# Four-layer graph network stack with top-p attention in two steps

A Trainium2 kernel in Tile, and a series of changes to it. Each change is traced through the code, then its result is given.

The kernel runs a mean-aggregation layer, two attention steps with a top-p cut, and two further graph layers. Rows go in 128-row tiles; TensorE forms products, those with `kS` and those with `adjt`, except its product with `adjn`, using an operand split into two F32R parts, VectorE finds the cut, ScalarE does exponentials and copies, and Pool queues gather and scatter rows. In `run_step` three tiles are in flight, with work hung on column chunks g; the gathers at `4 + k // 2` reach g = 7, so NLC is at least 8, `KEPT // NLC` covers all 16 kept columns only when NLC divides 16, and since N = 8192 would need 224 KiB for `xh`, `x1` and `kS` alone, N = 4096, NT = 32 and NLC = 8. Rows whose cut is not settled cheaply are listed in `list_d` and redone by `put_off` jobs, generators advanced twice per tile, and then by `left_over`. Tile derives the ordering from each tile's readers and writers, and a slot passes on once all accessors of its earlier tile are done.

## The inputs

The reference program's inputs, by name, type and shape:

~~~text
x: float32 [4096, 256]
adj: float32 [4096, 4096]
L0_gnn_W: float32 [512, 256]
L0_gnn_b: float32 [256]
L1_gnn_W1: float32 [64, 256]
L1_gnn_W2: float32 [64, 64]
L1_gnn_W3: float32 [64, 256]
L1_gnn_U1: float32 [2, 256, 256]
L1_gnn_U2: float32 [2, 256, 256]
L1_gnn_ln_g: float32 [256]
L1_gnn_ln_b: float32 [256]
L2_gnn_weight: float32 [513, 256]
L2_gnn_bias: float32 [256]
L3_gnn_W: float32 [256, 256]
L3_gnn_b: float32 [256]
~~~

## The kernel

This version passes the check below.

~~~python
import math
from contextlib import ExitStack
import numpy as np
import concourse.bass as bass
import concourse.tile as tile
from concourse import mybir
from concourse.masks import make_identity
from concourse._compat import with_exitstack
F32 = mybir.dt.float32
I32 = mybir.dt.int32
U8 = mybir.dt.uint8
F32R = mybir.dt.float32r
AF = mybir.ActivationFunctionType
ALU = mybir.AluOpType
AX = mybir.AxisListType
PSUM = bass.MemoryType.PSUM
DRAM = bass.MemoryType.DRAM
P = 128
D = 256
DA = 64
STEPS = 2
TOP_P = 0.9
LN_EPS = 1e-5
UPPER = -4096
BITS_HI = 0x3F800001
ALL_BITS = 30
NG = 16
PROBES = 5
LATER = (1, 4)
KEPT = 16
MATCHES_LATER = 3
MATCHES = 1
PAD = 8 * MATCHES_LATER
AIM = 0.65
TINY = 1e-18
@with_exitstack
def gnn_stack(ctx, tc, x, adjt, adjn, w0, b0, w1, w2t, w3t, u1t, u2t, ln_g, ln_b, w2, b2, w3, b3, out):
    nc = tc.nc
    N = x.shape[0]
    NT = N // P
    LC = min(512, N)
    NLC = N // LC
    JP = min(8, NT)
    NJP = NT // JP
    J0 = min(4, NT)
    BITS_LO = int(np.array(0.09 / N, np.float32).view(np.int32))
    const = ctx.enter_context(tc.tile_pool(name="const", bufs=1))
    xpool = ctx.enter_context(tc.tile_pool(name="xpool", bufs=1))
    hpool = ctx.enter_context(tc.tile_pool(name="hpool", bufs=1))
    work = ctx.enter_context(tc.tile_pool(name="work", bufs=2))
    dram = ctx.enter_context(tc.tile_pool(name="dram", bufs=1, space=DRAM))
    ps_two = ctx.enter_context(tc.tile_pool(name="ps_two", bufs=1, space=PSUM))
    ps_acc = ctx.enter_context(tc.tile_pool(name="ps_acc", bufs=1, space=PSUM))
    ps_tr = ctx.enter_context(tc.tile_pool(name="ps_tr", bufs=2, space=PSUM))
    ps_lg = ctx.enter_context(tc.tile_pool(name="ps_lg", bufs=2, space=PSUM))
    mm_bank = ps_two.tile([P, 2, D], F32, name="mm_bank")
    acc_bank = ps_two.tile([P, 2, D], F32, name="acc_bank")
    turns = {"mm": 0, "acc": 0}
    def half(bank):
        turns[bank] ^= 1
        return (mm_bank if bank == "mm" else acc_bank)[:, turns[bank], :]
    def load_bcast(pool, src, name):
        t = pool.tile([P, src.shape[0]], F32, name=name)
        nc.scalar.dma_start(t, src[None, :].to_broadcast([P, src.shape[0]]))
        return t
    keys = ExitStack()
    kS = keys.enter_context(tc.tile_pool(name="keys", bufs=1)).tile([P, N], F32R, name="kS")
    ident = const.tile([P, P], F32, name="ident")
    make_identity(nc, ident)
    ones_col = const.tile([P, 1], F32, name="ones_col")
    nc.vector.memset(ones_col, 1.0)
    mhalf = const.tile([P, 1], F32, name="mhalf")
    nc.vector.memset(mhalf, -0.5)
    rs = const.tile([P, NT], F32, name="rs")
    dinv = const.tile([P, NT], F32, name="dinv")
    nef = const.tile([P, NT], F32, name="nef")
    wq_sb = const.tile([P, 2, 2 * DA], F32, name="wq_sb")
    w3t_sb = const.tile([P, 2, 2 * DA], F32, name="w3t_sb")
    x1_d = dram.tile([N, D], F32, name="x1_d")
    x1b_d = dram.tile([N, D], F32, name="x1b_d")
    x2_d = dram.tile([N + P, D], F32, name="x2_d")
    x3_d = dram.tile([N, D], F32, name="x3_d")
    xa_d = dram.tile([N + P, D], F32, name="xa_d")
    xf_d = dram.tile([N, D], F32, name="xf_d")
    list_d = [dram.tile([N + P, 1], I32, name=f"list{n}_d") for n in range(STEPS)]
    h_d = dram.tile([N + P, D], F32, name="h_d")
    k_d = dram.tile([N + P, P], F32, name="k_d")
    def rows(t, it):
        return t[it * P : (it + 1) * P, :]
    def all_rows(t):
        return t.rearrange("(t p) d -> p t d", p=P)
    def load_w(pool, src, name):
        t = pool.tile([P, src.shape[0] // P, src.shape[1]], F32, name=name)
        nc.scalar.dma_start(t, src.rearrange("(c p) o -> p c o", p=P))
        return t
    def adj_piece(pool, src, it, c, tag, jp=JP, bufs=4):
        t = pool.tile([P, jp, P], F32R, tag=tag, name=f"{tag}_{it}_{c}", bufs=bufs)
        nc.gpsimd.dma_start(t, src[it, :, c * jp : (c + 1) * jp, :])
        return t
    def split(up, dst, src):
        nc.vector.tensor_scalar(up, src.bitcast(I32), UPPER, None, op0=ALU.bitwise_and)
        nc.scalar.copy(dst[:, :, :D], up.bitcast(F32))
        nc.vector.tensor_sub(dst[:, :, D:], src, up.bitcast(F32))
    def load_halves(scratch, src, queue):
        xh = hpool.tile([P, NT, 2 * D], F32R, tag="H", name="xh")
        W = J0 * D
        for c in range(NT // J0):
            s = slice(c * J0, (c + 1) * J0)
            t, up = (scratch[:, k * W : (k + 1) * W].rearrange("p (j d) -> p j d", d=D) for k in (c % 2, 2 + c % 2))
            if queue is None:
                t = src[:, s, :]
            else:
                queue.dma_start(t, all_rows(src)[:, s, :])
            split(up.bitcast(I32), xh[:, s, :], t)
        return xh
    def adj_matmul(pool, acc, it, halves, jp, each=None):
        for c in range(NT // jp):
            a = adj_piece(pool, adjt, it, c, "adjt", jp)
            for j in range(jp):
                jt = c * jp + j
                nc.tensor.matmul(acc, a[:, j, :], halves(jt), start=(jt == 0), stop=(jt == NT - 1))
            if each is not None:
                each(c, a)
    def transposed(*srcs):
        n = 2 * len(srcs)
        ps = ps_tr.tile([P, 4, P], F32, tag="tr", name="tr")
        for s, src in enumerate(srcs):
            for c in range(2):
                nc.tensor.transpose(ps[:, 2 * s + c, :], src[:, c * P : (c + 1) * P], ident)
        t = work.tile([P, 4, P], F32, tag="xt", name="xt")
        nc.scalar.copy(t[:, :n, :], ps[:, :n, :])
        return t
    def ln_stats(t):
        st = work.tile([P, 6], F32, tag="bn6", name="bn6")
        nc.vector.bn_stats(st, t)
        mv = work.tile([P, 2], F32, tag="bn2", name="bn2")
        nc.vector.bn_aggr(mv, st)
        ve = work.tile([P, 1], F32, tag="ve", name="ve")
        nc.vector.tensor_scalar(ve, mv[:, 1:2], LN_EPS, None, op0=ALU.add)
        r = work.tile([P, 1], F32, tag="rstd", name="rstd")
        nc.gpsimd.tensor_tensor(r, ve, mhalf, op=ALU.pow)
        return mv, r
    def ln_apply(dst, t, stats):
        mv, r = stats
        nc.vector.tensor_scalar(dst, t, mv[:, 0:1], r, op0=ALU.subtract, op1=ALU.mult)
    def upper(ps):
        up = work.tile([P, P], I32, tag="upk", name="upk", bufs=1)
        nc.vector.tensor_scalar(up, ps.bitcast(I32), UPPER, None, op0=ALU.bitwise_and)
        return up.bitcast(F32)
    def make_keys(xt, dst):
        ps = half("mm")
        for c in range(2):
            nc.tensor.matmul(ps[:, :P], w3t_sb[:, c, :], xt[:, c, :], start=(c == 0), stop=(c == 1))
        up = upper(ps[:, :P])
        nc.scalar.copy(dst[:DA, :], up[:DA, :])
        nc.vector.tensor_sub(dst[DA:, :], ps[DA:, :P], up[DA:, :])
    with tc.tile_pool(name="l0", bufs=1) as l0, tc.tile_pool(name="l0w", bufs=2) as l0w:
        x0h = load_halves(l0.tile([P, 4 * J0 * D], F32, name="scratch"), x, nc.scalar)
        w0_sb = load_w(l0, w0, "w0_sb")
        lb_sb = load_bcast(l0, ln_b, "lb_sb")
        b0_sb = load_bcast(l0, b0, "b0_sb")
        w1_sb = l0.tile([DA, D], F32, name="w1_sb")
        nc.scalar.dma_start(w1_sb, w1)
        w2t_sb = l0.tile([DA, DA], F32, name="w2t_sb")
        nc.scalar.dma_start(w2t_sb, w2t)
        for c in range(2):
            ps = half("mm")
            nc.tensor.matmul(ps[:, :DA], w1_sb[:, c * P : (c + 1) * P], w2t_sb, start=True, stop=True)
            for h in range(2):
                nc.scalar.copy(wq_sb[:, c, h * DA : (h + 1) * DA], ps[:, :DA])
        for h in range(2):
            nc.scalar.dma_start(w3t_sb[:, :, h * DA : (h + 1) * DA], w3t.rearrange("(c p) o -> p c o", p=P))
        x1 = xpool.tile([P, NT, D], F32, tag="X", name="x1")
        def l0_main(it):
            acc = ps_acc.tile([P, 512], F32, tag=("acc", "nef")[it % 2], name="acc")
            W = J0 * P
            sums = l0w.tile([P, W], F32, tag="sums", name="sums")
            def partial(c, a):
                a = a.bitcast(F32).rearrange("p j i -> p (j i)")
                for k in range(0, JP * P, W):
                    if c == 0 and k == W:
                        nc.vector.tensor_add(sums, a[:, :W], a[:, W : 2 * W])
                    elif c > 0:
                        nc.vector.tensor_add(sums, sums, a[:, k : k + W])
                if c + 1 == NJP:
                    for k in (W // 2, W // 4):
                        nc.vector.tensor_add(sums[:, :k], sums[:, :k], sums[:, k : 2 * k])
            adj_matmul(l0w, acc, it, lambda jt: x0h[:, jt, :], JP, partial)
            return acc, sums
        def l0_degrees(it, sums):
            pd = half("acc")
            nc.tensor.matmul(pd[:, 0:1], sums[:, :P], ones_col, start=True, stop=True)
            deg = pd[:, 0:1]
            rd = work.tile([P, 1], F32, tag="rdeg", name="rdeg")
            nc.vector.tensor_scalar(rd, deg, 1.0, None, op0=ALU.max)
            nc.vector.reciprocal(rd, rd)
            d1 = work.tile([P, 1], F32, tag="deg1", name="deg1")
            nc.vector.tensor_scalar(d1, deg, 1.0, None, op0=ALU.add)
            nc.vector.reciprocal(rs[:, it : it + 1], d1)
            nc.gpsimd.tensor_tensor(dinv[:, it : it + 1], d1, mhalf, op=ALU.pow)
            return rd
        def l0_agg(acc, rd):
            agg = l0w.tile([P, D], F32, tag="agg", name="agg")
            nc.scalar.activation(agg, acc[:, :D], AF.Copy, scale=rd)
            nc.vector.scalar_tensor_tensor(agg, acc[:, D:], rd, agg, op0=ALU.mult, op1=ALU.add)
            return agg
        def l0_end(it, agg):
            xi = l0w.tile([P, D], F32, tag="x0i", name="x0i")
            nc.scalar.dma_start(xi, rows(x, it))
            xt = transposed(xi, agg)
            ps = half("mm")
            for c in range(4):
                nc.tensor.matmul(ps, xt[:, c, :], w0_sb[:, c, :], start=(c == 0), stop=(c == 3))
            t = l0w.tile([P, D], F32, tag="t", name="t")
            nc.vector.tensor_add(t, ps, b0_sb)
            nc.vector.scalar_tensor_tensor(t, t, 0.0, xi, op0=ALU.max, op1=ALU.add)
            ln_apply(x1[:, it, :], t, ln_stats(t))
            x1b = l0w.tile([P, D], F32, tag="x1b", name="x1b")
            nc.vector.tensor_add(x1b, x1[:, it, :], lb_sb)
            nc.sync.dma_start(rows(x1_d, it), x1[:, it, :])
            nc.sync.dma_start(rows(x1b_d, it), x1b)
        def l0_keys(it):
            make_keys(transposed(x1[:, it, :]), kS[:, it * P : (it + 1) * P])
        acc = None
        for it in range(NT + 2):
            if 1 <= it <= NT:
                agg = l0_agg(acc, l0_degrees(it - 1, sums))
            if it < NT:
                acc, sums = l0_main(it)
            if it >= 2:
                l0_keys(it - 2)
            if 1 <= it <= NT:
                l0_end(it - 1, agg)
    with tc.tile_pool(name="l1", bufs=1, reuse_waits="tile") as l1:
        cur = {"late": False, "n": 0}
        ones_sq = l1.tile([P, P], F32, name="ones_sq")
        nc.vector.memset(ones_sq, 1.0)
        before = l1.tile([P, P], F32, name="before")
        nc.gpsimd.affine_select(before, ones_sq, pattern=[[1, P]], compare_op=ALU.is_gt, fill=0.0, base=0,
                                channel_multiplier=-1)
        ident_r = l1.tile([P, P], F32R, name="ident_r")
        nc.vector.tensor_copy(ident_r, ident)
        upto = l1.tile([P, PAD], F32, name="upto")
        nc.gpsimd.iota(upto, pattern=[[1, PAD]], base=0, channel_multiplier=0, allow_small_or_imprecise_dtypes=True)
        spare = l1.tile([P, 1], F32, name="spare")
        nc.gpsimd.iota(spare, pattern=[[0, 1]], base=N, channel_multiplier=1, allow_small_or_imprecise_dtypes=True)
        spare0 = l1.tile([P, 1], F32, name="spare0")
        nc.vector.memset(spare0, 0.0)
        blank = l1.tile([P, NT], I32, name="blank")
        nc.gpsimd.iota(blank, pattern=[[0, NT]], base=N, channel_multiplier=1)
        for t in list_d:
            nc.sync.dma_start(t[:N, :].rearrange("(k p) o -> p (k o)", p=P), blank)
        def load_u(n):
            for name, src in (("u1", u1t), ("u2", u2t)):
                t = l1.tile([P, 2, D], F32, tag=name, name=name)
                nc.scalar.dma_start(t, src[n].rearrange("(c p) o -> p c o", p=P))
                cur[name] = t
        def query(xi):
            xt = transposed(xi)
            ps = half("mm")
            for c in range(2):
                nc.tensor.matmul(ps[:, :P], wq_sb[:, c, :], xt[:, c, :], start=(c == 0), stop=(c == 1))
            up = upper(ps[:, :P])
            q = [work.tile([P, P], F32R, tag=f"q{k}", name=f"q{k}") for k in range(2)]
            nc.scalar.copy(q[0], up)
            nc.vector.tensor_sub(q[1], ps[:, :P], up)
            return q
        def first_queries(src):
            qs = []
            for i in range(2):
                t = work.tile([P, D], F32, tag="h", name="xq")
                nc.sync.dma_start(t, rows(src, i))
                qs.append(query(t))
            return qs
        def logits_chunk(l, q, c):
            s = slice(c * LC, (c + 1) * LC)
            pl = ps_lg.tile([P, 512], F32, tag="lg", name="lg")
            for k in range(2):
                nc.tensor.matmul(pl[:, :LC], q[k], kS[:, s], start=(k == 0), stop=(k == 1))
            nc.scalar.copy(l[:, s], pl[:, :LC])
        def logits_in(l):
            nc.vector.memset(l[:, N:], -1.0)
            return l
        def small(tag, w=1, dt=F32, bufs=2):
            if cur["late"]:
                return cur["lw"].tile([P, w], dt, tag=tag, name=f"{tag}_l", bufs=2 if w == 1 else 1)
            return work.tile([P, w], dt, tag=tag, name=tag, bufs=bufs)
        GW = max(N // NG, 8)
        ngr = N // GW
        def groups(src, dst, ngr=ngr):
            for g in range(ngr):
                nc.vector.max(dst[:, 8 * g : 8 * g + 8], src[:, g * GW : (g + 1) * GW])
        NQ = 4
        QW = N // NQ
        spare_row = l1.tile([P, 4 * QW], U8, name="spare_row")
        no_e = spare_row[:, 4 * P : 4 * P + QW]
        def sparse(st):
            return cur["n"] == 0 and st["tile"] is not None
        def exp_rows(st):
            e = st["e"][:, :N]
            st["z"] = z = small("z")
            if sparse(st):
                zq = small("zq", NQ)
                for c in range(NQ):
                    nc.scalar.activation(no_e, e[:, c * QW : (c + 1) * QW], AF.Exp, bias=st["m"], scale=1.0,
                                         accum_out=zq[:, c : c + 1])
                nc.vector.tensor_reduce(z, zq, axis=AX.X, op=ALU.add)
            else:
                nc.scalar.activation(e, e, AF.Exp, bias=st["m"], scale=1.0, accum_out=z)
            st["thr"] = small("thr")
            nc.vector.tensor_scalar(st["thr"], z, TOP_P, None, op0=ALU.mult)
        def peak_groups(st):
            st["cand"] = cand = small("cand", 8 * ngr)
            groups(st["e"], cand)
            st["m"] = m = small("m")
            nc.vector.tensor_reduce(m, cand, axis=AX.X, op=ALU.max)
            nc.vector.tensor_scalar(m, m, -1.0, None, op0=ALU.mult)
            st["base"] = None
        def peak(st):
            st["m"] = m = small("m")
            nc.vector.tensor_reduce(m, st["e"][:, :N], axis=AX.X, op=ALU.max)
            nc.vector.tensor_scalar(m, m, -1.0, None, op0=ALU.mult)
        def bracket(st):
            e, thr = st["e"][:, :N], st["thr"]
            lo, hi, pr = small("lo", 2, I32), small("hi", 2, I32), small("pr", 2, I32)
            mass = {id(t): t[:, 1:2].bitcast(F32) for t in (lo, hi, pr)}
            junk = spare_row
            nc.vector.memset(lo[:, 0:1], BITS_LO)
            nc.vector.tensor_copy(mass[id(lo)], st["z"])
            nc.vector.memset(hi[:, 0:1], BITS_HI)
            nc.vector.memset(mass[id(hi)], 0.0)
            for k in range(PROBES):
                if k == 0:
                    nc.vector.memset(pr[:, 0:1], (BITS_LO + BITS_HI) // 2)
                else:
                    a, b, c = small("pa"), small("pb"), small("pc")
                    nc.vector.tensor_sub(a, mass[id(hi)], thr)
                    nc.vector.tensor_sub(b, mass[id(lo)], mass[id(hi)])
                    nc.vector.tensor_sub(c, lo[:, 0:1], hi[:, 0:1])
                    nc.vector.reciprocal(b, b)
                    nc.vector.scalar_tensor_tensor(a, a, -AIM, b, op0=ALU.mult, op1=ALU.mult)
                    nc.vector.tensor_scalar(a, a, 0.05, None, op0=ALU.max)
                    nc.vector.scalar_tensor_tensor(a, a, 0.95, c, op0=ALU.min, op1=ALU.mult)
                    nc.vector.tensor_add(pr[:, 0:1], a, hi[:, 0:1])
                nc.vector.scalar_tensor_tensor(junk, e, pr[:, 0:1].bitcast(F32), e, op0=ALU.is_ge, op1=ALU.mult,
                                               accum_out=mass[id(pr)])
                f = small("pf", 1, I32)
                nc.vector.tensor_tensor(f, mass[id(pr)], thr, op=ALU.is_ge)
                nc.vector.copy_predicated(lo, f.to_broadcast([P, 2]), pr)
                f = small("pf", 1, I32)
                nc.vector.tensor_tensor(f, mass[id(pr)], thr, op=ALU.is_lt)
                nc.vector.copy_predicated(hi, f.to_broadcast([P, 2]), pr)
                yield
            st["base"] = mass[id(hi)]
            st["cand"] = cand = small("cand", 8 * ngr)
            for c in range(NQ):
                part = spare_row.bitcast(F32)[:, :QW]
                q = slice(c * QW, (c + 1) * QW)
                nc.vector.scalar_tensor_tensor(part, e[:, q], hi[:, 0:1].bitcast(F32), e[:, q], op0=ALU.is_lt, op1=ALU.mult)
                groups(part, cand[:, c * 8 * ngr // NQ : (c + 1) * 8 * ngr // NQ], ngr // NQ)
                yield
        def tops(st, rounds):
            cand = st["cand"]
            W = 8 * rounds
            st["top"] = top = small("top", W + 1)
            nc.vector.tensor_reduce(top[:, W:], cand.rearrange("p (g k) -> p g k", k=8)[:, :, 7], axis=AX.X, op=ALU.max)
            if sparse(st):
                st["at"] = small("cols", W, mybir.dt.uint32)
            for r in range(rounds):
                t8 = top[:, 8 * r : 8 * r + 8]
                nc.vector.max(t8, cand)
                if sparse(st):
                    nc.vector.max_index(st["at"][:, 8 * r : 8 * r + 8], t8, st["e"][:, :N])
                if r + 1 < rounds:
                    nc.vector.match_replace(cand, t8, cand, -3e38)
        def pick(st, rounds):
            top, thr, base = st["top"], st["thr"], st["base"]
            W = 8 * rounds
            cs = small("cs", W + 1)
            if base is None:
                nc.vector.memset(cs[:, 0:1], 0.0)
                te = small("te", W + 1)
                nc.scalar.activation(te, top, AF.Exp, bias=st["m"], scale=1.0)
            else:
                nc.vector.tensor_copy(cs[:, 0:1], base)
                te = top
            nc.vector.memset(cs[:, W:], 3e38)
            nc.vector.tensor_tensor_scan(cs[:, 1:W], te[:, : W - 1], te[:, : W - 1], cs[:, 0:1], op0=ALU.add, op1=ALU.max)
            under, part = small("under", W), small("part", W)
            count = small("count")
            nc.vector.tensor_scalar(under, cs[:, :W], thr, 0.0, op0=ALU.is_lt, op1=ALU.add, accum_out=count)
            nc.vector.scalar_tensor_tensor(part, cs[:, 1:], thr, under, op0=ALU.is_ge, op1=ALU.mult)
            st["t"] = t = small("t_thr")
            nc.vector.scalar_tensor_tensor(part, part, 1.0, te[:, :W], op0=ALU.mult, op1=ALU.mult, accum_out=t)
            st["left"] = left = small("left")
            nc.vector.tensor_scalar(part, te[:, :W], t, 0.0, op0=ALU.is_ge, op1=ALU.add, accum_out=left)
            nc.vector.tensor_sub(left, left, count)
            st["bad"] = bad = small("bad")
            nc.vector.tensor_tensor(bad, te[:, W - 1 : W], te[:, W:], op=ALU.max)
            nc.vector.tensor_tensor(bad, bad, t, op=ALU.is_ge)
            most = 0.0 if sparse(st) else 8.0 * (MATCHES if base is None else MATCHES_LATER)
            nc.vector.scalar_tensor_tensor(bad, left, most, bad, op0=ALU.is_gt, op1=ALU.max)
            if sparse(st):
                same = small("same")
                for r in range(8, W, 8):
                    nc.vector.tensor_tensor(same, top[:, r - 1 : r], top[:, r : r + 1], op=ALU.is_equal)
                    nc.vector.tensor_tensor(bad, bad, same, op=ALU.max)
                st["w"] = w = small("w", W)
                kept = small("kept")
                nc.vector.scalar_tensor_tensor(w, te[:, :W], t, te[:, :W], op0=ALU.is_ge, op1=ALU.mult, accum_out=kept)
                whole(st, kept)
        def whole(st, kept):
            nc.vector.tensor_scalar(kept, kept, 1e-12, None, op0=ALU.max)
            st["sc"] = sc = small("sc")
            nc.vector.reciprocal(sc, kept)
        def flag(st):
            pb = half("mm")
            later = st.get("later")
            if later is None:
                nc.tensor.matmul(pb[:1, 0:1], st["bad"], ones_col, start=True, stop=True)
                st["nb"] = small("nbad", 1, I32)[:1, :]
                nc.scalar.copy(st["nb"], pb[:1, :1])
                return
            nc.tensor.matmul(pb[:, 0:1], ones_sq, st["bad"], start=True, stop=True)
            nc.tensor.matmul(pb[:, 1:2], before, st["bad"], start=True, stop=True)
            sofar, slot = small("sofar"), small("slot")
            nc.vector.tensor_add(sofar, later["base"], pb[:, 0:1])
            at, ids = small("at", 1, I32), small("ids", 1, I32)
            nc.vector.scalar_tensor_tensor(slot, pb[:, 1:2], later["base"], spare, op0=ALU.add, op1=ALU.subtract)
            nc.vector.scalar_tensor_tensor(at, slot, st["bad"], spare, op0=ALU.mult, op1=ALU.add)
            nc.vector.tensor_scalar(ids, spare, float(st["tile"] * P - N), None, op0=ALU.add)
            later["base"] = sofar
            nc.gpsimd.indirect_dma_start(
                out=list_d[cur["n"]], out_offset=bass.IndirectOffsetOnAxis(ap=at[:, 0:1], axis=0), in_=ids, in_offset=None)
        def bit_by_bit(st):
            e, thr, t = st["e"][:, :N], st["thr"], st["t"]
            h, fl, room = small("mass"), small("flip", 1, I32), small("room")
            s = spare_row
            ti = t.bitcast(I32)
            nc.vector.memset(ti, 1 << (ALL_BITS - 1))
            for b in range(ALL_BITS - 1, -1, -1):
                nc.vector.scalar_tensor_tensor(s, e, t, e, op0=ALU.is_ge, op1=ALU.mult, accum_out=h)
                nc.vector.tensor_scalar(fl, h, thr, float(1 << b), op0=ALU.is_lt, op1=ALU.mult)
                nc.vector.scalar_tensor_tensor(ti, fl, (1 << b) >> 1, ti, op0=ALU.bitwise_or, op1=ALU.bitwise_xor)
            nc.vector.scalar_tensor_tensor(s, e, t, e, op0=ALU.is_gt, op1=ALU.mult, accum_out=h)
            nc.vector.tensor_sub(room, h, thr)
            nc.vector.reciprocal(h, t)
            nc.vector.tensor_mul(room, room, h)
            nc.vector.tensor_scalar(s, e, t, 0.0, op0=ALU.is_equal, op1=ALU.add, accum_out=h)
            nc.vector.tensor_add(room, room, h)
            nc.vector.tensor_scalar(room, room, -TINY, None, op0=ALU.mult)
            for c in range(NQ):
                eh = e[:, c * QW : (c + 1) * QW]
                s = spare_row.bitcast(F32)[:, :QW]
                nc.vector.tensor_scalar(s, eh, t, TINY, op0=ALU.is_equal, op1=ALU.mult)
                nc.vector.tensor_tensor_scan(s, s, ones_col.to_broadcast([P, QW]), room, op0=ALU.add, op1=ALU.min)
                nc.vector.tensor_copy(room, s[:, QW - 1 :])
                nc.vector.scalar_tensor_tensor(s, eh, t, s, op0=ALU.subtract, op1=ALU.add)
                nc.vector.scalar_tensor_tensor(eh, s, 0.0, eh, op0=ALU.is_gt, op1=ALU.mult)
            nc.vector.memset(t, 1e-37)
            nc.vector.memset(st["left"], 0.0)
        def settle(st, loop=False):
            e, t, left = st["e"], st["t"], st["left"]
            if loop:
                bit_by_bit(st)
            elif st.get("later") is None:
                v = nc.vector.value_load(st["nb"][0:1, 0:1])
                with tc.If(v > 0):
                    bit_by_bit(st)
            M = 8 * (MATCHES if st["base"] is None else MATCHES_LATER)
            if not loop:
                go, no, match = small("go", PAD)[:, :M], small("no", PAD)[:, :M], small("match", PAD)[:, :M]
                nc.vector.tensor_scalar(go, upto[:, :M], left, None, op0=ALU.is_lt)
                nc.vector.tensor_scalar(no, go, -1.0, None, op0=ALU.add)
                nc.vector.scalar_tensor_tensor(match, go, t, no, op0=ALU.mult, op1=ALU.add)
                for k in range(0, M, 8):
                    nc.vector.match_replace(st["e"], match[:, k : k + 8], st["e"], 0.0)
                    yield
            kq = small("kq", NQ)
            for c in range(NQ):
                q = slice(c * QW, (c + 1) * QW)
                nc.vector.scalar_tensor_tensor(e[:, q], e[:, q], t, e[:, q], op0=ALU.is_ge, op1=ALU.mult,
                                               accum_out=kq[:, c : c + 1])
            kept = small("kept")
            nc.vector.tensor_reduce(kept, kq, axis=AX.X, op=ALU.add)
            whole(st, kept)
        def gather(st, k):
            st["G"][k] = g = cur["w"].tile([P, D], F32, tag="G", name="G", bufs=8)
            nc.gpsimd.indirect_dma_start(
                out=g, out_offset=None, in_=x1_d, in_offset=bass.IndirectOffsetOnAxis(ap=st["at"][:, k : k + 1], axis=0))
        GP = LC // P
        def neighbours(n, i, g, acc_r, pn, xf):
            JA = 2 * GP if n == 0 else GP
            if g * GP % JA == 0:
                cur["a"] = adj_piece(cur["w"], adjt, i, g * GP // JA, "adjq", JA, cur["adj_bufs"])
                if pn is not None:
                    cur["b"] = adj_piece(cur["w"], adjn, i, g * GP // JA, "adjn", JA, 2)
            for j in range(GP):
                jt = g * GP + j
                nc.tensor.matmul(acc_r, cur["a"][:, jt % JA, :], xf[:, jt, :], start=(jt == 0), stop=False)
            if g + 1 == NLC:
                nc.tensor.matmul(acc_r, ident_r, xf[:, i, :], start=False, stop=True)
            if pn is not None:
                for j in range(GP):
                    jt = g * GP + j
                    nc.tensor.matmul(pn[:, :P], cur["a"][:, jt % JA, :], cur["b"][:, jt % JA, :], start=(jt == 0),
                                     stop=(jt == NT - 1))
        def r_acc():
            return ps_acc.tile([P, 512], F32, tag="acc", name="acc_r", bufs=1)
        def r_end(i, acc_r, pn):
            xf_new = work.tile([P, D], F32, tag="xf_new", name="xf_new", bufs=1)
            nc.scalar.activation(xf_new, acc_r[:, :D], AF.Copy, scale=rs[:, i : i + 1])
            nc.vector.scalar_tensor_tensor(xf_new, acc_r[:, D:], rs[:, i : i + 1], xf_new, op0=ALU.mult, op1=ALU.add)
            if pn is not None:
                junk = spare_row.bitcast(F32)[:, :P]
                nc.vector.scalar_tensor_tensor(junk, pn[:, :P], 1.0, ident, op0=ALU.mult, op1=ALU.mult,
                                               accum_out=nef[:, i : i + 1])
            nc.sync.dma_start(rows(xf_d, i), xf_new)
        def r_ahead(i):
            acc_r = r_acc()
            for g in range(NLC):
                neighbours(0, i, g, acc_r, None, cur["next"])
            r_end(i, acc_r, None)
        def pieces(n, st, nxt, ops, with_r=True):
            G = GP
            few = st is not None and sparse(st)
            if st is not None:
                e = st["e"]
                acc_a = half("acc")
                if "xf" not in st:
                    fetch(n, st)
            with_r = with_r and nxt is not None
            if with_r:
                i = nxt["tile"]
                acc_r, pn = r_acc(), None
                if n == 0:
                    pn = ps_acc.tile([P, 512], F32, tag="nef", name="nef_ps", bufs=1)
            ats = {}
            def turn(g):
                ps = ps_tr.tile([P, 4, P], F32, tag="tr", name="at_ps")
                for j in range(G):
                    nc.tensor.transpose(ps[:, j, :], e[:, (g * G + j) * P : (g * G + j + 1) * P], ident)
                at = cur["w"].tile([P, G, P], F32, tag="at", name="at", bufs=1 + n)
                ats[g] = at
                nc.scalar.copy(at[:, :G, :], ps[:, :G, :])
            if st is not None and not few:
                turn(0)
            for g in range(NLC):
                if nxt is not None:
                    logits_chunk(nxt["e"], nxt["q"], g)
                if few:
                    per = KEPT // NLC
                    for k in range(g * per, (g + 1) * per):
                        dg = cur["w"].tile([P, P], F32, tag="dg", name="dg", bufs=3)
                        nc.scalar.activation(dg, ident, AF.Copy, scale=st["w"][:, k : k + 1])
                        nc.tensor.matmul(acc_a, dg, st["G"][k], start=(k == 0), stop=(k == KEPT - 1))
                        if k + 8 < KEPT:
                            gather(st, k + 8)
                elif st is not None:
                    if g + 1 < NLC:
                        turn(g + 1)
                    for j in range(G):
                        jt = g * G + j
                        nc.tensor.matmul(acc_a, ats[g][:, j, :], cur["xa"][:, jt, :], start=(jt == 0),
                                         stop=(jt == NT - 1))
                if with_r and st is not None:
                    neighbours(n, i, g, acc_r, pn, cur["xf"])
                for f in ops.get(g, ()):
                    f()
            if with_r and st is None:
                for g in range(NLC):
                    neighbours(n, i, g, acc_r, pn, cur["xf"])
            if st is not None:
                xa_new = work.tile([P, D], F32, tag="xa_new", name="xa_new", bufs=1)
                nc.scalar.activation(xa_new, acc_a, AF.Copy, scale=st["sc"])
                if n + 1 < STEPS:
                    put(xa_d, st, xa_new)
                st["xa"] = xa_new
            if with_r:
                r_end(i, acc_r, pn)
        def put(dst, st, t):
            if st["tile"] is None:
                nc.gpsimd.indirect_dma_start(
                    out=dst, out_offset=bass.IndirectOffsetOnAxis(ap=st["to"][:, 0:1], axis=0), in_=t, in_offset=None)
            else:
                nc.sync.dma_start(rows(dst, st["tile"]), t)
        def fetch(n, st):
            i = st["tile"]
            for key, src in (("xf", xf_d), ("res", h_d if n else x1_d), ("x1", x1b_d)):
                if n == 0 and (key == "x1" or key == "res" and i is not None):
                    continue
                if i is None:
                    st[key] = gathered(src, st, key)
                else:
                    st[key] = work.tile([P, D], F32, tag=key, name=key, bufs=1)
                    nc.sync.dma_start(st[key], rows(src, i))
            if n == 0 and i is not None:
                st["res"] = cur["xa"][:, i, :]
        def gathered(src, st, tag):
            t = work.tile([P, D], F32, tag=tag, name=tag, bufs=1)
            nc.gpsimd.indirect_dma_start(
                out=t, out_offset=None, in_=src[:N, :], in_offset=bass.IndirectOffsetOnAxis(ap=st["from"][:, 0:1], axis=0))
            return t
        def mix(n, st):
            xt = transposed(st["xf"], st["xa"])
            ps = half("mm")
            for c in range(4):
                u = cur["u1" if c < 2 else "u2"]
                nc.tensor.matmul(ps, xt[:, c, :], u[:, c % 2, :], start=(c == 0), stop=(c == 3))
            h = work.tile([P, D], F32, tag="h", name="h")
            nc.vector.tensor_add(h, ps, st["res"])
            if n + 1 < STEPS:
                put(h_d, st, h)
                ps = half("mm")
                for c in range(2):
                    nc.tensor.matmul(ps[:, :P], xt[:, 2 + c, :], w3t_sb[:, c, :], start=(c == 0), stop=(c == 1))
                up = upper(ps[:, :P])
                kt = work.tile([P, P], F32, tag="kt", name="kt", bufs=1)
                nc.scalar.copy(kt[:, :DA], up[:, :DA])
                nc.vector.tensor_sub(kt[:, DA:], ps[:, DA:P], up[:, DA:])
                put(k_d, st, kt)
            return h
        def after(n, st):
            def s1():
                st["h"] = mix(n, st)
            def s2():
                h = st["h"]
                mv, r = ln_stats(h)
                nc.vector.scalar_tensor_tensor(h, h, mv[:, 0:1], cur["g"], op0=ALU.subtract, op1=ALU.mult)
                nc.vector.scalar_tensor_tensor(h, h, r, st["x1"], op0=ALU.mult, op1=ALU.add)
                ln_apply(h, h, ln_stats(h))
                put(x2_d, st, h)
            return [s1] if n + 1 < STEPS else [s1, s2]
        def take_up(n, slots, e):
            st = {"tile": None, "e": logits_in(e)}
            st["to"] = to = small("to", 1, I32)
            nc.sync.dma_start(to, list_d[n][slots, :])
            st["from"] = fr = small("from", 1, I32)
            nc.vector.tensor_scalar(fr, to, float(N - 1), None, op0=ALU.min)
            q = query(gathered(xa_d if n else x1_d, st, "xf_new"))
            for c in range(NLC):
                logits_chunk(e, q, c)
            return st
        def put_off(n, k, e, later):
            base = work.tile([P, 1], F32, tag="base", name="base", bufs=2)
            nc.vector.tensor_scalar(base, later["base"], float((k + 1) * P), None, op0=ALU.max)
            later["base"] = base
            st = take_up(n, slice(k * P, (k + 1) * P), e)
            yield st
            peak(st)
            exp_rows(st)
            yield
            yield from bracket(st)
            tops(st, 8)
            pick(st, 8)
            flag(st)
            yield
            yield from settle(st)
        def left_over(n, e, later):
            count = work.tile([P, 1], I32, tag="count_l", name="count_l", bufs=1)
            nc.vector.tensor_scalar(count, later["base"], float(P - 1 - LATER[n] * P), 0.0, op0=ALU.add, op1=ALU.max)
            nc.vector.tensor_scalar(count, count, P.bit_length() - 1, None, op0=ALU.arith_shift_right)
            v = nc.values_load(count[0:1, 0:1], min_val=0, max_val=NT - LATER[n])
            with tc.For_i(0, v, 1) as k:
                cur["late"] = True
                st = take_up(n, bass.ds(k * P + LATER[n] * P, P), e)
                peak(st)
                exp_rows(st)
                st["t"], st["left"], st["base"] = small("t_thr"), small("left"), None
                for _ in settle(st, True):
                    pass
                pieces(n, st, None, {})
                for f in after(n, st):
                    f()
                cur["late"] = False
        def run_step(n, es):
            later = {"base": spare0}
            tiles = {}
            last = []
            jobs = []
            def advance(job):
                cur["late"] = True
                st = next(job["stages"], "end")
                cur["late"] = False
                if st == "end":
                    return True
                if st is not None:
                    job["st"] = st
                return False
            def finish(job, last):
                while not advance(job):
                    pass
                ops = {}
                for k, fs in enumerate(last):
                    ops[k + 1] = fs
                cur["late"] = True
                pieces(n, job["st"], None, ops)
                cur["late"] = False
                return [[f] for f in after(n, job["st"])]
            starts = {min((k + 1) * NT // LATER[n] - 1, NT - 2): k for k in range(LATER[n])}
            for i in range(-2, NT):
                st = tiles.pop(i, None)
                cd = tiles.get(i + 1)
                nxt = None
                if i + 2 < NT:
                    q = cur["qs"][i + 2] if i < 0 else query(cur["xa"][:, i + 2, :])
                    nxt = {"tile": i + 2, "q": q, "e": logits_in(es[i % 2]), "later": later, "G": {}}
                    tiles[i + 2] = nxt
                ops = {}
                def at(g, f, *args):
                    ops.setdefault(g, []).append(lambda: f(*args))
                for g, fs in zip((1, 2), last):
                    for f in fs:
                        at(g, f)
                if cd is not None:
                    peak_groups(cd)
                    at(1, exp_rows, cd)
                for job in jobs:
                    at(1, advance, job)
                if cd is not None:
                    rounds = 8 if n else KEPT // 8
                    at(2, tops, cd, rounds)
                    at(2, pick, cd, rounds)
                    at(4, flag, cd)
                    if n == 0:
                        for k in range(8):
                            at(4 + k // 2, gather, cd, k)
                    else:
                        at(5, lambda cd: [None for _ in settle(cd)], cd)
                for job in jobs:
                    at(6, advance, job)
                if i + 1 == NT and n == 0:
                    cur["next"] = load_halves(es[1 - NT % 2], xf_d, nc.sync)
                pieces(n, st, nxt, ops, n == 0 or i >= 0)
                last = [[f] for f in after(n, st)] if st is not None else []
                if i in starts:
                    k = starts[i]
                    if len(jobs) > (i == NT - 2):
                        last = finish(jobs.pop(0), last)
                    e = es[NT % 2] if k + 1 == LATER[n] else es[2]
                    jobs.append({"stages": put_off(n, k, e, later)})
            if n == 0:
                for fs in last:
                    for f in fs:
                        f()
                last = []
                cur["late"] = True
                fetch(n, jobs[0]["st"])
                cur["late"] = False
                for i in range(2):
                    r_ahead(i)
            for job in jobs:
                last = finish(job, last)
            for fs in last:
                for f in fs:
                    f()
            left_over(n, es[NT % 2], later)
        for n in range(STEPS):
            cur["n"] = n
            with tc.tile_pool(name=f"step{n}", bufs=2, reuse_waits="tile") as cur["w"], \
                    tc.tile_pool(name=f"late{n}", bufs=1, reuse_waits="tile") as cur["lw"]:
                es = [cur["w"].tile([P, N + PAD], F32, tag=f"e{k}", name="e", bufs=1) for k in range(2 + n)]
                cur["adj_bufs"] = 3 if n else 2
                if n == 0:
                    cur["xa"] = x1
                    cur["qs"] = [query(x1[:, i, :]) for i in range(2)]
                    cur["xf"] = load_halves(es[1], x1, None)
                else:
                    cur["g"] = load_bcast(cur["lw"], ln_g, "g_sb")
                    cur["qs"] = first_queries(xa_d)
                    k_rows = es[1][:, :N].rearrange("p (t d) -> p t d", d=P)
                    for c in range(NLC):
                        s = slice(c * GP, (c + 1) * GP)
                        nc.sync.dma_start(k_rows[:, s, :], all_rows(k_d[:N, :])[:, s, :])
                        ps = ps_tr.tile([P, 4, P], F32, tag="tr", name="kt_ps")
                        for j in range(GP):
                            nc.tensor.transpose(ps[:, j, :], k_rows[:, c * GP + j, :], ident)
                        k = kS[:, c * LC : (c + 1) * LC].rearrange("p (j d) -> p j d", d=P)
                        (nc.vector.tensor_copy if c % 2 else nc.scalar.copy)(k, ps[:, :GP, :])
                    cur["xf"] = cur.pop("next")
                    cur["xa"] = xa = xpool.tile([P, NT, D], F32, tag="X", name="xa")
                    for c in range(NJP):
                        s = slice(c * JP, (c + 1) * JP)
                        nc.scalar.dma_start(xa[:, s, :], all_rows(xa_d[:N, :])[:, s, :])
                load_u(n)
                run_step(n, es)
    keys.close()
    with tc.tile_pool(name="l23", bufs=1, reuse_waits="tile") as l23:
        w2_sb = load_w(l23, w2[: 2 * D, :], "w2_sb")
        w2e_sb = load_bcast(l23, w2[2 * D, :], "w2e_sb")
        b2_sb = load_bcast(l23, b2, "b2_sb")
        w3_sb = load_w(l23, w3, "w3_sb")
        b3_sb = load_bcast(l23, b3, "b3_sb")
        x2h = load_halves(l23.tile([P, 4 * J0 * D], F32, name="scratch"), x2_d[:N, :], nc.sync)
        yh = [pool.tile([P, NT // 2, 2 * D], F32R, tag="X", name=f"yh{k}") for k, pool in enumerate((xpool, l23))]
        dinv2 = l23.tile([P, NT], F32, name="dinv2")
        nc.vector.tensor_mul(dinv2, dinv, dinv)
        def main(it, halves):
            acc = ps_acc.tile([P, 512], F32, tag=("acc", "nef")[it % 2], name="acc")
            adj_matmul(l23, acc, it, halves, JP)
            return acc
        def l2_end(it, acc):
            nn = l23.tile([P, D], F32, tag="agg", name="agg", bufs=2)
            nc.scalar.copy(nn, acc[:, :D])
            nc.vector.tensor_add(nn, nn, acc[:, D:])
            xi = l23.tile([P, D], F32, tag="res", name="x2i", bufs=2)
            nc.sync.dma_start(xi, rows(x2_d, it))
            xt = transposed(xi, nn)
            ps = half("mm")
            for c in range(4):
                nc.tensor.matmul(ps, xt[:, c, :], w2_sb[:, c, :], start=(c == 0), stop=(c == 3))
            nc.vector.tensor_add(xi, xi, b2_sb)
            t = l23.tile([P, D], F32, tag="t", name="t", bufs=2)
            nc.vector.scalar_tensor_tensor(t, w2e_sb, nef[:, it : it + 1], ps, op0=ALU.mult, op1=ALU.add)
            nc.vector.tensor_add(t, t, xi)
            x3 = l23.tile([P, D], F32, tag="h", name="x3", bufs=2)
            ln_apply(x3, t, ln_stats(t))
            nc.sync.dma_start(rows(x3_d, it), x3)
            y = l23.tile([P, 1, D], F32, tag="y", name="y", bufs=2)
            nc.vector.tensor_scalar(y[:, 0, :], x3, dinv[:, it : it + 1], None, op0=ALU.mult)
            up = l23.tile([P, 1, D], I32, tag="up", name="up", bufs=2)
            split(up, yh[2 * it // NT][:, it % (NT // 2), None, :], y)
        def l3_end(it, acc):
            x3 = l23.tile([P, D], F32, tag="res", name="x3i", bufs=2)
            nc.sync.dma_start(x3, rows(x3_d, it))
            a = l23.tile([P, D], F32, tag="agg", name="agg", bufs=2)
            nc.scalar.activation(a, acc[:, :D], AF.Copy, scale=dinv[:, it : it + 1])
            nc.vector.scalar_tensor_tensor(a, acc[:, D:], dinv[:, it : it + 1], a, op0=ALU.mult, op1=ALU.add)
            nc.vector.scalar_tensor_tensor(a, x3, dinv2[:, it : it + 1], a, op0=ALU.mult, op1=ALU.add)
            xt = transposed(a)
            ps = half("mm")
            for c in range(2):
                nc.tensor.matmul(ps, xt[:, c, :], w3_sb[:, c, :], start=(c == 0), stop=(c == 1))
            t = l23.tile([P, D], F32, tag="t", name="t", bufs=2)
            nc.vector.tensor_add(t, ps, b3_sb)
            nc.vector.scalar_tensor_tensor(t, t, 0.0, x3, op0=ALU.max, op1=ALU.add)
            o = l23.tile([P, D], F32, tag="h", name="o", bufs=2)
            ln_apply(o, t, ln_stats(t))
            nc.sync.dma_start(rows(out, it), o)
        for halves, end in ((lambda jt: x2h[:, jt, :], l2_end), (lambda jt: yh[2 * jt // NT][:, jt % (NT // 2), :], l3_end)):
            acc = None
            for it in range(NT):
                new = main(it, halves)
                if acc is not None:
                    end(it - 1, acc)
                acc = new
            end(NT - 1, acc)
def kernel(x, adj, L0_gnn_W, L0_gnn_b, L1_gnn_W1, L1_gnn_W2, L1_gnn_W3, L1_gnn_U1, L1_gnn_U2,
           L1_gnn_ln_g, L1_gnn_ln_b, L2_gnn_weight, L2_gnn_bias, L3_gnn_W, L3_gnn_b):
    import concourse.bacc as bacc
    from concourse.bass_utils import run_bass_kernel_spmd
    x = np.asarray(x)[::-1]
    adj = np.asarray(adj)[::-1, ::-1]
    n = adj.shape[0]
    blocks = adj.reshape(n // P, P, n // P, P)
    ins = {
        "x": x,
        "adjt": blocks.transpose(0, 3, 2, 1),
        "adjn": blocks.transpose(2, 1, 0, 3),
        "w0": L0_gnn_W,
        "b0": L0_gnn_b,
        "w1": L1_gnn_W1,
        "w2t": np.asarray(L1_gnn_W2).T,
        "w3t": np.asarray(L1_gnn_W3).T,
        "u1t": np.asarray(L1_gnn_U1).transpose(0, 2, 1),
        "u2t": np.asarray(L1_gnn_U2).transpose(0, 2, 1),
        "ln_g": L1_gnn_ln_g,
        "ln_b": L1_gnn_ln_b,
        "w2": L2_gnn_weight,
        "b2": L2_gnn_bias,
        "w3": L3_gnn_W,
        "b3": L3_gnn_b,
    }
    nc = bacc.Bacc("TRN2", target_bir_lowering=False, num_devices=1)
    arrays, args = {}, []
    for name, a in ins.items():
        a = np.ascontiguousarray(a)
        arrays[f"in_{name}"] = a
        args.append(nc.dram_tensor(f"in_{name}", a.shape, mybir.dt.from_np(a.dtype), kind="ExternalInput").ap())
    out = nc.dram_tensor("out", (n, D), F32, kind="ExternalOutput").ap()
    with tile.TileContext(nc) as tc:
        gnn_stack(tc, *args, out)
    r = run_bass_kernel_spmd(nc, [arrays], core_ids=[0])
    return r.results[0]["out"][::-1]
~~~

## The check

Each version is built for the chip and then run in the instruction-level simulator with its race detector on. The run must end, and the outputs must be finite and agree with the reference within bounds. A version can fail by a data race (a PSUM bank conflict among them), a semaphore race, a deadlock, NaN or inf, wrong values, a read of memory that it has not written, or a refusal by the build. The simulator fills memory that was never written with NaN and refuses most reads of bytes that still belong to an earlier tile. Tile gives a tile its slot at its first write; tiles of one tag take their slots in the order in which the code first writes them, while other ready work may be reordered; a deadlock over slots is found when the kernel is built.

## Change 1, to the kernel above

~~~diff
--- before.py
+++ after.py
@@ -540,7 +540,7 @@
                 ps = ps_tr.tile([P, 4, P], F32, tag="tr", name="at_ps")
                 for j in range(G):
                     nc.tensor.transpose(ps[:, j, :], e[:, (g * G + j) * P : (g * G + j + 1) * P], ident)
-                at = cur["w"].tile([P, G, P], F32, tag="at", name="at", bufs=1 + n)
+                at = cur["w"].tile([P, G, P], F32, tag="at", name="at", bufs=2)
                 ats[g] = at
                 nc.scalar.copy(at[:, :G, :], ps[:, :G, :])
             if st is not None and not few:
~~~

The change gives the transposed-row tile `at` in `turn` two slots in both steps, where step 0 had one and step 1 had two. Two things are to be checked: whether the `step0` pool has room in SBUF for a second `at` slot beside its other tiles, and whether the matmuls reading `ats[g]` are finished before a later `turn` copies into the same slot.

With N = 4096 the pools open before `step0` take, padded to 32 bytes per tile, const 3008, xpool 32768, hpool 65536, keys 16384, work 20448 and `l1` 10016: 148160 bytes per partition. The Trainium skill's page "SBUF — State Buffer" gives 208 KiB usable, 212992 bytes, so at most 64832 remain. `step0` holds two `e` tiles (32960), `adjq`, `adjn` and `G` (8192 each), `dg` (1536) and now two `at` slots of 2048: 63168. That fits and leaves at most 1664.

The pool `late0` opens beside it. Its tiles, among them `cand` 512, `top` and `cs` 288 each, `under` and `part` 256 each, and the two-slot [P, 1] scalars, come to 3232. It cannot be placed.

In the loop, `turn(g + 1)` precedes the four matmuls on `ats[g]`. With two slots, the copy for chunk g + 2 waits for those four matmuls, which read only chunk g and `cur["xa"]`. The slot order holds; the missing room in `late0` decides, and the build stops there.

Verdict: the build refuses it.

Result: the version was refused by the build.

~~~text
ValueError: Not enough space for pool "late0" with 3.15625 kb per partition, max_allocated=0 in MemoryType.SB. There was 1.46875 kb per partition left
  Pool allocated at kernel.py:761
  line 882, in kernel: gnn_stack(tc, *args, out)
~~~

## Change 2, to the kernel above

~~~diff
--- before.py
+++ after.py
@@ -386,7 +386,7 @@
                 te = top
             nc.vector.memset(cs[:, W:], 3e38)
             nc.vector.tensor_tensor_scan(cs[:, 1:W], te[:, : W - 1], te[:, : W - 1], cs[:, 0:1], op0=ALU.add, op1=ALU.max)
-            under, part = small("under", W), small("part", W)
+            under, part = small("under", W, bufs=1), small("part", W, bufs=1)
             count = small("count")
             nc.vector.tensor_scalar(under, cs[:, :W], thr, 0.0, op0=ALU.is_lt, op1=ALU.add, accum_out=count)
             nc.vector.scalar_tensor_tensor(part, cs[:, 1:], thr, under, op0=ALU.is_ge, op1=ALU.mult)
@@ -425,11 +425,14 @@
             nc.tensor.matmul(pb[:, 1:2], before, st["bad"], start=True, stop=True)
             sofar, slot = small("sofar"), small("slot")
             nc.vector.tensor_add(sofar, later["base"], pb[:, 0:1])
-            at, ids = small("at", 1, I32), small("ids", 1, I32)
+            at, ids = small("at", 1, I32, 4), small("ids", 1, I32, 4)
             nc.vector.scalar_tensor_tensor(slot, pb[:, 1:2], later["base"], spare, op0=ALU.add, op1=ALU.subtract)
             nc.vector.scalar_tensor_tensor(at, slot, st["bad"], spare, op0=ALU.mult, op1=ALU.add)
             nc.vector.tensor_scalar(ids, spare, float(st["tile"] * P - N), None, op0=ALU.add)
             later["base"] = sofar
+            if st["tile"] == NT - 1:
+                st["to"] = to = small("to_last", 1, I32, 1)
+                nc.vector.scalar_tensor_tensor(to, st["bad"], float(P), ids, op0=ALU.mult, op1=ALU.add)
             nc.gpsimd.indirect_dma_start(
                 out=list_d[cur["n"]], out_offset=bass.IndirectOffsetOnAxis(ap=at[:, 0:1], axis=0), in_=ids, in_offset=None)
         def bit_by_bit(st):
~~~

The change gives `under` and `part` one slot in `work`, gives `at` and `ids` four, and has `flag` compute an index `to_last` into `st["to"]` for the last tile. Two things are to be checked: whether all uses of `under` and `part` end before the next `pick` rewrites their slots, and whether `put` and its callers still choose the right destination rows once that tile carries `st["to"]`.

In `pick`, one VectorE `tensor_scalar` writes `under` and the next `scalar_tensor_tensor` reads it into `part`. `part` is then rewritten twice, while accumulating `t` and then `left`. Both are local names, and `whole` receives `kept`. All accessors lie in one call on VectorE and take their inputs from that call or, for `thr`, from the earlier `exp_rows`, so the next call's first write waits only for work that needs nothing from a later call. The two tags give back 512 bytes per partition; `at` and `ids` take 128 more and `to_last` 32, so `work` shrinks by 352.

`put` chooses by `st["tile"] is None`. The state that gains `to_last` has tile NT - 1 = 31, so its rows still go to `rows(dst, st["tile"])`. The states with tile None come from `take_up`, which fills its own "to" from `list_d`. The new value is `ids`, 3968 + p, plus 128 for a bad row, written once per step into its slot. The scatter into `list_d` keeps `at` and `ids`, and the added line writes neither. Both destinations stay right.

Verdict: it passes the check.

Result: the version passed the check.

## Change 3, to the kernel above

~~~diff
--- before.py
+++ after.py
@@ -551,7 +551,7 @@
                 if few:
                     per = KEPT // NLC
                     for k in range(g * per, (g + 1) * per):
-                        dg = cur["w"].tile([P, P], F32, tag="dg", name="dg", bufs=3)
+                        dg = cur["w"].tile([P, P], F32, tag="dg", name="dg", bufs=4)
                         nc.scalar.activation(dg, ident, AF.Copy, scale=st["w"][:, k : k + 1])
                         nc.tensor.matmul(acc_a, dg, st["G"][k], start=(k == 0), stop=(k == KEPT - 1))
                         if k + 8 < KEPT:
@@ -599,7 +599,7 @@
         def gathered(src, st, tag):
             t = work.tile([P, D], F32, tag=tag, name=tag, bufs=1)
             nc.gpsimd.indirect_dma_start(
-                out=t, out_offset=None, in_=src[:N, :], in_offset=bass.IndirectOffsetOnAxis(ap=st["from"][:, 0:1], axis=0))
+                out=t, out_offset=None, in_=src, in_offset=bass.IndirectOffsetOnAxis(ap=st["from"][:, 0:1], axis=0))
             return t
         def mix(n, st):
             xt = transposed(st["xf"], st["xa"])
~~~

The change gives the diagonal tile `dg` four slots, where it had three, and passes `gathered` the whole of `src` as the indirect source in place of `src[:N, :]`. Two things are to be checked: whether every row that `st["from"]` selects lies among rows of `src` already written and ordered before the read, and whether the `step0` pool has room for the fourth `dg` slot.

`take_up` sets `st["from"]` with `float(N - 1)` and `op0=ALU.min`, so each index lies in 0 to 4095. `xf_d`, `x1_d` and `x1b_d` have N rows, so for them `src` and `src[:N, :]` name the same bytes. `xa_d` and `h_d` have N + P rows; the extra 128 receive scatters for unused list entries and lie above every clamped index. The wider view still overlaps every `put` into rows 0 to N - 1, so those writes stay ordered before the read. This place holds.

For space, N = 4096. Padded to 32 bytes per tile, const takes 3008, xpool 32768, hpool 65536, keys 16384, work 20448 and `l1` 10016: 148160. Usable SBUF is at most 224 KiB less 16 KiB of descriptor scratch, 212992 bytes, so at most 64832 remain.

`step0` holds two `e` tiles (32960), `adjq`, `adjn` and `G` (8192 each), `at` (2048) and four `dg` slots of 512: 61632. At most 3200 are left. `late0` needs 3232 for its tiles, and the build cannot place it.

Verdict: the build refuses it.

Result: the version was refused by the build.

~~~text
ValueError: Not enough space for pool "late0" with 3.15625 kb per partition, max_allocated=0 in MemoryType.SB. There was 2.96875 kb per partition left
  Pool allocated at kernel.py:761
  line 882, in kernel: gnn_stack(tc, *args, out)
~~~

## Change 4, to the kernel above

~~~diff
--- before.py
+++ after.py
@@ -292,8 +292,7 @@
                 nc.vector.max(dst[:, 8 * g : 8 * g + 8], src[:, g * GW : (g + 1) * GW])
         NQ = 4
         QW = N // NQ
-        spare_row = l1.tile([P, 4 * QW], U8, name="spare_row")
-        no_e = spare_row[:, 4 * P : 4 * P + QW]
+        no_e = l1.tile([P, QW], U8, name="no_e")
         def sparse(st):
             return cur["n"] == 0 and st["tile"] is not None
         def exp_rows(st):
@@ -324,7 +323,7 @@
             e, thr = st["e"][:, :N], st["thr"]
             lo, hi, pr = small("lo", 2, I32), small("hi", 2, I32), small("pr", 2, I32)
             mass = {id(t): t[:, 1:2].bitcast(F32) for t in (lo, hi, pr)}
-            junk = spare_row
+            junk = l1.tile([P, N], U8, tag="s", name="junk")
             nc.vector.memset(lo[:, 0:1], BITS_LO)
             nc.vector.tensor_copy(mass[id(lo)], st["z"])
             nc.vector.memset(hi[:, 0:1], BITS_HI)
@@ -354,7 +353,7 @@
             st["base"] = mass[id(hi)]
             st["cand"] = cand = small("cand", 8 * ngr)
             for c in range(NQ):
-                part = spare_row.bitcast(F32)[:, :QW]
+                part = l1.tile([P, QW], F32, tag="s", name="part")
                 q = slice(c * QW, (c + 1) * QW)
                 nc.vector.scalar_tensor_tensor(part, e[:, q], hi[:, 0:1].bitcast(F32), e[:, q], op0=ALU.is_lt, op1=ALU.mult)
                 groups(part, cand[:, c * 8 * ngr // NQ : (c + 1) * 8 * ngr // NQ], ngr // NQ)
@@ -435,7 +434,7 @@
         def bit_by_bit(st):
             e, thr, t = st["e"][:, :N], st["thr"], st["t"]
             h, fl, room = small("mass"), small("flip", 1, I32), small("room")
-            s = spare_row
+            s = l1.tile([P, N], U8, tag="s", name="s")
             ti = t.bitcast(I32)
             nc.vector.memset(ti, 1 << (ALL_BITS - 1))
             for b in range(ALL_BITS - 1, -1, -1):
@@ -451,7 +450,7 @@
             nc.vector.tensor_scalar(room, room, -TINY, None, op0=ALU.mult)
             for c in range(NQ):
                 eh = e[:, c * QW : (c + 1) * QW]
-                s = spare_row.bitcast(F32)[:, :QW]
+                s = l1.tile([P, QW], F32, tag="s", name="s")
                 nc.vector.tensor_scalar(s, eh, t, TINY, op0=ALU.is_equal, op1=ALU.mult)
                 nc.vector.tensor_tensor_scan(s, s, ones_col.to_broadcast([P, QW]), room, op0=ALU.add, op1=ALU.min)
                 nc.vector.tensor_copy(room, s[:, QW - 1 :])
@@ -512,7 +511,7 @@
             nc.scalar.activation(xf_new, acc_r[:, :D], AF.Copy, scale=rs[:, i : i + 1])
             nc.vector.scalar_tensor_tensor(xf_new, acc_r[:, D:], rs[:, i : i + 1], xf_new, op0=ALU.mult, op1=ALU.add)
             if pn is not None:
-                junk = spare_row.bitcast(F32)[:, :P]
+                junk = l1.tile([P, P], F32, tag="s", name="junk")
                 nc.vector.scalar_tensor_tensor(junk, pn[:, :P], 1.0, ident, op0=ALU.mult, op1=ALU.mult,
                                                accum_out=nef[:, i : i + 1])
             nc.sync.dma_start(rows(xf_d, i), xf_new)
@@ -599,7 +598,7 @@
         def gathered(src, st, tag):
             t = work.tile([P, D], F32, tag=tag, name=tag, bufs=1)
             nc.gpsimd.indirect_dma_start(
-                out=t, out_offset=None, in_=src[:N, :], in_offset=bass.IndirectOffsetOnAxis(ap=st["from"][:, 0:1], axis=0))
+                out=t, out_offset=None, in_=src, in_offset=bass.IndirectOffsetOnAxis(ap=st["from"][:, 0:1], axis=0))
             return t
         def mix(n, st):
             xt = transposed(st["xf"], st["xa"])
~~~

The change replaces `spare_row` with a separate `no_e` and with scratch tiles sharing tag "s" in `l1`, and passes `gathered` all of `src`. Two things are to be checked: whether each "s" tile can be released before the next is first written, with `bracket` holding `junk` across yields, and whether the rows selected by `st["from"]` are written and ordered before `gathered` reads them.

`junk` in `bracket` serves five probes with yields between them. In step 0 the job's two advances at i = 31 reach only `exp_rows`; `finish` then runs the probes, the `part` tiles and `settle` back to back, after the last `r_end` with `pn`. In step 1 `pn` is None, and job 3 probes after job 2 is finished. Each "s" tile is done before the next is first written.

`st["from"]` is clamped to N - 1, so `gathered` selects only rows 0 to 4095; the wider view still overlaps every write to them. That holds.

Space decides. Tag "s" takes 4096 bytes, as `spare_row` did, but `no_e` is now 1024 more, so `l1` grows from 10016 to 11040. With const 3008, xpool 32768, hpool 65536, keys 16384 and work 20448 the sum is 149184. Of the 212992 bytes usable by the Trainium skill's page "SBUF — State Buffer", at most 63808 remain. `step0` takes 61120, leaving at most 2688, and `late0` needs 3232. That pool cannot be placed.

Verdict: the build refuses it.

Result: the version was refused by the build.

~~~text
ValueError: Not enough space for pool "late0" with 3.15625 kb per partition, max_allocated=0 in MemoryType.SB. There was 2.46875 kb per partition left
  Pool allocated at kernel.py:760
  line 881, in kernel: gnn_stack(tc, *args, out)
~~~

## Change 5, to the kernel above

~~~diff
--- before.py
+++ after.py
@@ -352,13 +352,14 @@
                 nc.vector.copy_predicated(hi, f.to_broadcast([P, 2]), pr)
                 yield
             st["base"] = mass[id(hi)]
-            st["cand"] = cand = small("cand", 8 * ngr)
+            st["cand"] = cand = small("cand", 8 * ngr, bufs=1)
             for c in range(NQ):
                 part = spare_row.bitcast(F32)[:, :QW]
                 q = slice(c * QW, (c + 1) * QW)
                 nc.vector.scalar_tensor_tensor(part, e[:, q], hi[:, 0:1].bitcast(F32), e[:, q], op0=ALU.is_lt, op1=ALU.mult)
                 groups(part, cand[:, c * 8 * ngr // NQ : (c + 1) * 8 * ngr // NQ], ngr // NQ)
-                yield
+                if c > 0:
+                    yield
         def tops(st, rounds):
             cand = st["cand"]
             W = 8 * rounds
@@ -376,7 +377,7 @@
         def pick(st, rounds):
             top, thr, base = st["top"], st["thr"], st["base"]
             W = 8 * rounds
-            cs = small("cs", W + 1)
+            cs = small("cs", W + 1, bufs=1)
             if base is None:
                 nc.vector.memset(cs[:, 0:1], 0.0)
                 te = small("te", W + 1)
~~~

The change requests one slot for `cand` in `bracket` and for `cs` in `pick`, and drops the yield after the first quarter of the candidate loop. Two things are to be checked: whether every read of `cs` can finish before the next `pick` writes that slot, and whether `advance` and `finish` still run each job's stages in a valid order with one yield fewer.

In `pick`, `cs` gets column 0, column W and the scan between them; it is read by the `tensor_scalar` into `under` and the `scalar_tensor_tensor` into `part`. All five run on VectorE within one call, and `te` comes from the same state's `top`. The next `pick`'s first write waits for these alone, so one slot suffices without a circle. `bracket` runs under `advance`, which sets `cur["late"] = True`; there `small` already gives one slot to any width but 1, so `cand` keeps its count.

A job now yields once with `st`, once after `exp_rows`, five times for probes, three for quarters, once after `flag` and 24 / 8 = 3 times in `settle`: 14, and the fifteenth advance ends it. Jobs 0 to 2 of step 1 each get 16 advances; the last calls `next` on an ended generator and receives "end" again, as does `finish`. `job["st"]` stays from the first advance. Quarters 0 and 1 share `spare_row`, and `groups` reads the first before the second overwrites it, an order that tracking keeps. The stages stay in order.

Verdict: it passes the check.

Result: the version passed the check.

## Change 6, to the kernel above

~~~diff
--- before.py
+++ after.py
@@ -579,7 +579,7 @@
             if with_r:
                 r_end(i, acc_r, pn)
         def put(dst, st, t):
-            if st["tile"] is None:
+            if "to" in st:
                 nc.gpsimd.indirect_dma_start(
                     out=dst, out_offset=bass.IndirectOffsetOnAxis(ap=st["to"][:, 0:1], axis=0), in_=t, in_offset=None)
             else:
@@ -647,10 +647,14 @@
             later["base"] = base
             st = take_up(n, slice(k * P, (k + 1) * P), e)
             yield st
-            peak(st)
-            exp_rows(st)
-            yield
-            yield from bracket(st)
+            if n == 0:
+                peak_groups(st)
+                exp_rows(st)
+            else:
+                peak(st)
+                exp_rows(st)
+                yield
+                yield from bracket(st)
             tops(st, 8)
             pick(st, 8)
             flag(st)
~~~

The change makes `put` choose its indirect path by the presence of "to" in `st`, and lets `put_off` in step 0 use `peak_groups` and `exp_rows` without `bracket`. Two things are to be checked: whether `pick` and `settle`, with `base` None and 64 candidates, cut each postponed row correctly or flag it in `bad`, and whether "to" is present in exactly the states whose rows need indirect writes.

`peak_groups` keeps eight logits from each of 16 groups and sets `st["base"] = None`. `sparse` is false for tile None, so `exp_rows` replaces `e` by exponentials. `tops(st, 8)` sorts 64 logits and puts the largest group eighth in column 64; `pick` sends all 65 through the same `AF.Exp` and bias, so `te` equals the entries of `e`. A row becomes `bad` if either of the last two columns reaches `t`, or if `left` exceeds 8.0. `settle` removes up to M = 8 ties, the same limit, and any flagged row makes it run `bit_by_bit` over all of `e`. Every row is cut or flagged. In `late0`, `te` adds 288 bytes while seven `bracket` tags drop 352.

`take_up` puts "to" into the dict it creates with `"tile": None`; `put_off` and `left_over` both use it. `run_step` builds its states with the keys tile, q, e, later and G. No other line stores "to", so the two tests agree. At i = 31 the first advance stores `job["st"]`, the second reaches `flag`, and `finish` runs `settle` before `pieces` writes rows.

Verdict: it passes the check.

Result: the version passed the check.
